# A change to a kernel

A Trainium2 kernel in Tile. Each change is traced through the code before it is run; then its result is given, and at the end why.

## The inputs

From the reference program:

~~~python
kernel_name = 'mk_gnn_resnorm_d1_gnn_r8_4d5555'
~~~

The reference program's inputs, by name, type and shape:

~~~text
x: float32 [12500, 128]
src: int32 [200000]
dst: int32 [200000]
edge_type_9: int32 [200000]
L0_gnn_W_msg: float32 [128, 128]
L0_gnn_b_msg: float32 [128]
L0_gnn_edge_embed: float32 [9, 128]
L0_gnn_W_ih: float32 [384, 128]
L0_gnn_W_hh: float32 [384, 128]
L0_gnn_b_ih: float32 [384]
L0_gnn_b_hh: float32 [384]
~~~

## The kernel

This version passes the check below. Lines that stand in the diff are not repeated here, as marked.

~~~python
import math
from contextlib import ExitStack
import numpy as np
import concourse.bass as bass
import concourse.tile as tile
from concourse import mybir
from concourse._compat import with_exitstack
F32 = mybir.dt.float32
F32R = mybir.dt.float32r
BF = mybir.dt.bfloat16
F16 = mybir.dt.float16
I32 = mybir.dt.int32
AF = mybir.ActivationFunctionType
OP = mybir.AluOpType
AX = mybir.AxisListType
PSUM = bass.MemoryType.PSUM
DRAM = bass.MemoryType.DRAM
N, E, H, NT = 12500, 200000, 128, 9
P = 128
NB = (N + P - 1) // P
CH = 256
NCHUNK = (N + CH - 1) // CH
ROWS = (E + P - 1) // P
FAR = 30000
# ... lines 25 to 83 stand in the diff
    c97 = [consts.tile([97, CH], F32R, name=f"c97_{i}") for i in range(2)]
# ... lines 85 to 90 stand in the diff
        wih = pool.tile([P, 3 * H], F32, name="wih")
        for a, b in ((0, 2), (1, 0), (2, 1)):
            S.dma_start(out=wih[:, a * H:(a + 1) * H], in_=W_ihT[:, b * H:(b + 1) * H])
        S.dma_start(out=whh, in_=W_hhT)
        bm = pool.tile([P, 1], F32, name="bm")
        S.dma_start(out=bm, in_=b_msgT)
        em = pool.tile([P, NT], F32, name="em")
        S.dma_start(out=em, in_=embT)
        bi = pool.tile([1, 2, 512], F32, name="bi")
        V.memset(bi, 0.0)
# ... lines 101 to 112 stand in the diff
        V.tensor_copy(r97, zero)
        V.tensor_copy(r97[:NT, :3 * H], pc[:NT, :3 * H])
        V.tensor_tensor(r97[32:32 + NT, :3 * H], pc[:NT, :3 * H], r97[:NT, :3 * H].bitcast(F32), op=OP.subtract)
        bs = pool.tile([1, 512], F32, name="bs")
        V.tensor_tensor(bs, bi[:, 0], bi[:, 1], op=OP.add)
        V.tensor_copy(r97[64:65], bs)
        V.tensor_tensor(r97[96:97], bs, r97[64:65].bitcast(F32), op=OP.subtract)
        V.memset(zero[64:65, :CH], 1.0)
# ... lines 121 to 154 stand in the diff
        nodes = min(CH, N - n0)
        nb = len(blocks)
# ... lines 157 to 299 stand in the diff
        with tc.tile_pool(name="gs", bufs=1) as gs, tc.tile_pool(name="gw", bufs=2) as gw, \
# ... lines 301 to 306 stand in the diff
            V.memset(ca[96:97], 1.0)
            with tc.For_i(0, ROWS) as i:
                ed = gw.tile([P, 3], I32, name="ed", tag="ed")
                S.dma_start(out=ed, in_=rec[bass.ds(i, 1)].rearrange("a e k -> (a e) k"))
                ef = gw.tile([P, 2], F32, name="ef", tag="ef")
                V.tensor_copy(ef[:, 0:1], ed[:, 0:1])
                V.tensor_scalar(ef[:, 1:2], ed[:, 2:3], 0.0, float(NT - 1), op0=OP.max, op1=OP.min)
                rows = gw.tile([P, H], F32, name="grow", tag="grow")
                G.indirect_dma_start(out=rows, out_offset=None, in_=x,
                                     in_offset=bass.IndirectOffsetOnAxis(ap=ed[:, 1:2], axis=0))
                eq = gw.tile([P, NT], F32, name="geq", tag="geq")
                V.tensor_scalar(eq, iota32[:, :NT], ef[:, 1:2], None, op0=OP.is_equal)
# ... lines 319 to 325 stand in the diff
                    p2 = gp.tile([P, 512], F32, name="p2", tag="p2")
                    T.matmul(p2[:NT, :w], eq, oh[:, :w], start=True, stop=True)
                    V.tensor_tensor(ca[:NT, k:k + w], ca[:NT, k:k + w], p2[:NT, :w], op=OP.add)
            V.tensor_copy(ca[32:32 + NT], ca[:NT])
# ... lines 330 to 336 stand in the diff
    nc = build(arrays)
    r = _run(nc, [arrays], core_ids=[0])
    return r.results[0]["out_0_dram"]
def lay_out(v):
    c = np.ascontiguousarray
    rec = np.zeros((EROWS * P, 3), np.int32)
    rec[:, 0] = FAR
    rec[:E, 0] = v["dst"]
    rec[:E, 1] = v["src"]
    rec[:E, 2] = v["edge_type_9"]
    dst = c(rec[:ROWS * P, 0])
    g = "L0_gnn_"
    return {f"in_{k}_dram": a for k, a in {
        "x": c(v["x"]),
        "xT": c(v["x"].T),
        "rec": rec.reshape(EROWS, P, 3),
        "dst_rows": dst.reshape(ROWS, P),
        "dst_first": c(dst[::P]),
        "slots": slot_table(),
        "W_msg": c(v[g + "W_msg"]),
        "b_msgT": c(v[g + "b_msg"].reshape(H, 1)),
        "embT": c(v[g + "edge_embed"].T),
        "W_ihT": c(v[g + "W_ih"].T),
        "W_hhT": c(v[g + "W_hh"].T),
        "b_ih": c(v[g + "b_ih"].reshape(1, 3 * H)),
        "b_hh": c(v[g + "b_hh"].reshape(1, 3 * H)),
    }.items()}
def build(arrays):
    import concourse.bacc as _bacc
    nc = _bacc.Bacc("TRN2", target_bir_lowering=False, num_devices=1)
    args = [nc.dram_tensor(k, a.shape, mybir.dt.from_np(a.dtype), kind="ExternalInput").ap() for k, a in arrays.items()]
    args.append(nc.dram_tensor("out_0_dram", (N, H), F32, kind="ExternalOutput").ap())
    with tile.TileContext(nc) as tc:
        body(tc, *args)
    return nc
~~~

## The check

Each version is built for the chip and then run in the instruction-level simulator with its race detector on. The run must end, and the outputs must be finite and agree with the reference within bounds. A version can fail by a data race, a semaphore race, a deadlock, NaN or inf, wrong values, a read of memory that it has not written, or a refusal by the build. The simulator fills memory that was never written with NaN and refuses most reads of bytes that still belong to an earlier tile. Tile gives a tile its slot at its first write; tiles of one tag take their slots in the order in which the code first writes them, while other ready work may be reordered; a deadlock over slots is found when the kernel is built.

## Change 1, to the kernel above

~~~diff
--- before.py
+++ after.py
@@ -25,59 +25,102 @@
 EPS = 1e-5
 Z = 5.0
 SEG = 20000
+DENSE = 3072
+COLS = 5
+DIRECT = 48
 def _mu(a, b):
     return E * (math.sqrt(b / N) - math.sqrt(a / N))
 def _up(m):
-    return m + Z * math.sqrt(m) + 4
+    return m + Z * math.sqrt(m) + Z * Z / 6
 def _dn(m):
-    return m - Z * math.sqrt(m) - 4
+    return m - Z * math.sqrt(m) - Z * Z / 6
+def _tiles(m):
+    return math.ceil(_up(m) / P)
 def plan_gather(n0):
+    last = n0
+    while _tiles(_mu(last, N)) > P or _mu(last, N) > SEG:
+        last += 1
+    t = _tiles(_mu(last, N))
+    back = []
+    for i in range(t):
+        hi = N - 1
+        while hi > last and _up(_mu(hi, N)) <= P * i:
+            hi -= 1
+        lo = last
+        while lo < hi and _dn(_mu(lo + 1, N)) >= P * (i + 1):
+            lo += 1
+        back.append((None, E - P * (i + 1), lo, hi - lo + 1))
+    back.reverse()
     slots, s = [], n0
-    while s < N:
+    parts = math.ceil(_mu(n0, last) / SEG) or 1
+    size = _mu(n0, last) / parts
+    while s < last:
         e = s + 1
-        while e < N and _mu(s, e + 1) <= SEG:
+        while e < last and _mu(s, e + 1) <= size * 1.02:
             e += 1
-        tiles = math.ceil(_up(_mu(s, e)) / P)
-        for i in range(tiles):
+        for i in range(_tiles(_mu(s, e))):
             lo = s
             while lo < e - 1 and _up(_mu(s, lo + 1)) <= P * i:
                 lo += 1
             hi = e - 1
             while hi > lo and _dn(_mu(s, hi)) >= P * (i + 1):
                 hi -= 1
-            slots.append((s, i, lo, hi - lo + 1))
+            slots.append((s, P * i, lo, hi - lo + 1))
         s = e
-    return slots
-SLOTS = plan_gather(0)
-NG = (len(SLOTS) + P - 1) // P
-WMAX = max(w for _, _, _, w in SLOTS)
-EROWS = ROWS + max(i for _, i, _, _ in SLOTS) + 2
+    return back, slots
+def plan_dense(n0, n1):
+    best = {n0: (0.0, None)}
+    for n in range(n0, n1):
+        for w in range(1, min(COLS, n1 - n) + 1):
+            t = _tiles(_mu(n, n + w))
+            if w > 1 and t > 2:
+                break
+            cost = best[n][0] + t * (330 + w * 66)
+            if n + w not in best or cost < best[n + w][0]:
+                best[n + w] = cost, (n, w, t)
+    windows, n = [], n1
+    while n > n0:
+        windows.append(best[n][1])
+        n = windows[-1][0]
+    return windows[::-1]
+def batches(windows):
+    out = []
+    for w in windows:
+        if not out or sum(x[1] for x in out[-1]) + w[1] > COLS:
+            out.append([])
+        out[-1].append(w)
+    return out
+BACK, FORW = plan_gather(DENSE)
+WIN = [plan_dense(b * P, (b + 1) * P) for b in range(DENSE // P)]
+DSLOT = [(n, P * i, n, w) for b in WIN for n, w, t in b for i in range(t)]
+assert max(t for b in WIN for _, _, t in b) * P <= 2048
+NGF = (len(FORW) + P - 1) // P
+NGD = (len(DSLOT) + P - 1) // P
+WMAX = max(s[3] for s in BACK + FORW)
+EROWS = ROWS + max(s[1] for s in FORW + DSLOT) // P + 2
 def slot_table():
-    t = np.zeros((P, 3, NG), np.float32)
-    for k, (s, i, lo, w) in enumerate(SLOTS):
-        t[k % P, :, k // P] = s, P * i, lo
+    t = np.zeros((P, 3, 1 + NGF + NGD), np.float32)
+    for g0, slots in ((0, BACK), (1, FORW), (1 + NGF, DSLOT)):
+        for k, (s, off, lo, w) in enumerate(slots):
+            t[k % P, :, g0 + k // P] = s or 0, off, lo
     return t
 @with_exitstack
 def body(ctx, tc, x, xT, rec, dst_rows, dst_first, slots, W_msg, b_msgT, embT, W_ihT, W_hhT, b_ih, b_hh, out):
     nc = tc.nc
     V, A, T, G, S = nc.vector, nc.scalar, nc.tensor, nc.gpsimd, nc.sync
+    rec_flat = rec.rearrange("r e k -> (r e k)")
     consts = ctx.enter_context(tc.tile_pool(name="consts", bufs=1))
     dram = ctx.enter_context(tc.tile_pool(name="dram", bufs=1, space=DRAM))
     table = dram.tile([N, 3 * H], BF, name="table")
-    iota_i = consts.tile([P, 512], I32, name="iota_i")
-    G.iota(iota_i, pattern=[[1, 512]], base=0, channel_multiplier=0)
-    part_i = consts.tile([P, P], I32, name="part_i")
-    G.iota(part_i, pattern=[[1, P]], base=0, channel_multiplier=-1)
-    iota16 = consts.tile([P, 512], F16, name="iota16")
-    V.tensor_copy(iota16, iota_i)
-    iota32 = consts.tile([P, 512], F32, name="iota32")
-    V.tensor_copy(iota32, iota_i)
+    iota16 = consts.tile([P, NB * COLS], F16, name="iota16")
+    G.iota(iota16, pattern=[[1, NB * COLS]], base=0, channel_multiplier=0, allow_small_or_imprecise_dtypes=True)
+    iota32 = consts.tile([P, P], F32, name="iota32")
+    G.iota(iota32, pattern=[[1, P]], base=0, channel_multiplier=0, allow_small_or_imprecise_dtypes=True)
     ident = consts.tile([P, P], F32, name="ident")
-    V.tensor_scalar(ident, part_i, 0.0, None, op0=OP.is_equal)
-    mhalf = consts.tile([P, 2], F32, name="mhalf")
-    V.memset(mhalf, -0.5)
-    zrow = consts.tile([1, 512], BF, name="zrow")
-    V.memset(zrow, 0.0)
+    G.iota(ident, pattern=[[1, P]], base=0, channel_multiplier=-1, allow_small_or_imprecise_dtypes=True)
+    V.tensor_scalar(ident, ident, 0.0, None, op0=OP.is_equal)
+    zeros = consts.tile([P, 512], BF, name="zeros")
+    V.memset(zeros, 0.0)
     wfold = consts.tile([P, 3 * H], F32, name="wfold")
     whh = consts.tile([P, 3 * H], F32, name="whh")
     r97 = consts.tile([97, 512], F32R, name="r97")
@@ -85,6 +128,7 @@
     csum = consts.tile([NT, NCHUNK], F32, name="csum")
     ones9 = consts.tile([NT, 1], F32, name="ones9")
     V.memset(ones9, 1.0)
+    flag = consts.tile([1, 1], I32, name="flag")
     def weights(pool, ps):
         wm = pool.tile([P, H], F32, name="wm")
         S.dma_start(out=wm, in_=W_msg)
@@ -101,12 +145,12 @@
         for a, b in ((0, 2), (1, 0), (2, 1)):
             S.dma_start(out=bi[:, 0, a * H:(a + 1) * H], in_=b_ih[:, b * H:(b + 1) * H])
         S.dma_start(out=bi[:, 1, H:], in_=b_hh)
-        pf = ps.tile([P, 512], F32, name="acc", tag="acc")
+        pf = ps.tile([P, 512], F32, name="g", tag="g")
         T.matmul(pf[:, :3 * H], wm, wih, start=True, stop=True)
         V.tensor_copy(wfold, pf[:, :3 * H])
         emb = pool.tile([P, NT], F32, name="emb")
         V.tensor_scalar(emb, em, bm, None, op0=OP.add)
-        pc = ps.tile([P, 512], F32, name="acc", tag="acc")
+        pc = ps.tile([P, 512], F32, name="g", tag="g")
         T.matmul(pc[:NT, :3 * H], emb, wih, start=True, stop=True)
         zero = pool.tile([97, 512], F32, name="zero")
         V.memset(zero, 0.0)
@@ -121,34 +165,24 @@
         V.memset(zero[96:97, :CH], 1.0)
         for c in c97:
             V.tensor_copy(c, zero[:, :CH])
-    def build_table(pool, tmp):
-        step = 14
-        for c in range(0, NB, step):
-            nb = min(step, NB - c)
-            full = min(nb, N // P - c)
-            rest = N - (c + full) * P if full < nb else 0
-            xc = tmp.tile([P, step, H], F32, name="xc", tag="xc")
-            xp = pool.tile([P, step, 3, H], BF, name="xp", tag="xp")
-            rr = tmp.tile([P, step, H], F32, name="rr", tag="rr")
-            def move(n, p, f, b0):
-                rows = slice((c + b0) * P, (c + b0) * P + n * p)
-                f(xc[:p, b0:b0 + n], x[rows].rearrange("(b p) f -> p b f", p=p))
-            def store(n, p, b0):
-                rows = slice((c + b0) * P, (c + b0) * P + n * p)
-                S.dma_start(out=table[rows].rearrange("(b p) f -> p b f", p=p),
-                            in_=xp[:p, b0:b0 + n].rearrange("p b k f -> p b (k f)"))
-            move(full, P, lambda o, i: S.dma_start(out=o, in_=i), 0)
-            if rest:
-                move(1, rest, lambda o, i: S.dma_start(out=o, in_=i), full)
-            for p, b0, b1 in ((P, 0, full), (rest, full, nb)):
-                if p and b1 > b0:
-                    A.activation(xp[:p, b0:b1, 0], xc[:p, b0:b1], AF.Copy)
-                    V.tensor_tensor(rr[:p, b0:b1], xc[:p, b0:b1], xp[:p, b0:b1, 0], op=OP.subtract)
-                    A.activation(xp[:p, b0:b1, 1], rr[:p, b0:b1], AF.Copy)
-                    V.tensor_tensor(xp[:p, b0:b1, 2], rr[:p, b0:b1], xp[:p, b0:b1, 1], op=OP.subtract)
-            store(full, P, 0)
-            if rest:
-                store(1, rest, full)
+    def split(xp, tmp):
+        step = 7
+        full = N // P
+        V.memset(xp[:, full:], 0.0)
+        for c in list(range(0, full, step)) + [full]:
+            nb = min(step, full - c) or 1
+            p = P if c < full else N - full * P
+            rows = slice(c * P, c * P + nb * p)
+            xc = tmp.tile([P, step, H], F32, name="xc", tag="xc")[:p, :nb]
+            rr = tmp.tile([P, step, H], F32, name="rr", tag="rr")[:p, :nb]
+            part = [xp[:p, c:c + nb, k * H:(k + 1) * H] for k in range(3)]
+            S.dma_start(out=xc, in_=x[rows].rearrange("(b p) f -> p b f", p=p))
+            A.activation(part[0], xc, AF.Copy)
+            V.tensor_tensor(rr, xc, part[0], op=OP.subtract)
+            A.activation(part[1], rr, AF.Copy)
+            V.tensor_tensor(part[2], rr, part[1], op=OP.subtract)
+            S.dma_start(out=table[rows].rearrange("(b p) f -> p b f", p=p), in_=xp[:p, c:c + nb])
+            yield
     def gru(st, cc, cr, k, work, ps, tag):
         n0 = k * CH
         blocks = [(b, min(P, N - n0 - b * P)) for b in range(CH // P) if n0 + b * P < N]
@@ -157,143 +191,335 @@
         xt = work.tile([P, CH], F32, name="xt", tag="xt")
         S.dma_start(out=xt[:, :nodes], in_=xT[:, n0:n0 + nodes])
         xn = work.tile([P, nb, H], F32, name="xn", tag="xn")
-        if nodes % P:
-            V.memset(xn[:, nb - 1], 0.0)
-        for b, p in blocks:
-            S.dma_start(out=xn[:p, b], in_=x[n0 + b * P:n0 + b * P + p])
         rz = work.tile([P, nb, 2 * H], F32, name="rz", tag="rz")
         t = work.tile([P, nb, H], F32, name="t", tag="t")
         if nodes % P:
-            V.memset(rz[:, nb - 1], 0.0)
-            V.memset(t[:, nb - 1], 0.0)
+            for y in (xn, rz, t):
+                V.memset(y[:, nb - 1], 0.0)
+        for b, p in blocks:
+            S.dma_start(out=xn[:p, b], in_=x[n0 + b * P:n0 + b * P + p])
         for b, p in blocks:
             g = ps.tile([P, 512], F32, name="g", tag=tag)
             c = slice(b * P, b * P + p)
             T.matmul(g[:p], cc[:, c], cr, start=True, stop=False)
             T.matmul(g[:p, H:], xt[:, c], whh, start=False, stop=False)
+            yield 870
             T.matmul(g[:p, :3 * H], st[:, c], wfold, start=False, stop=True)
             A.activation(rz[:p, b], g[:p, H:3 * H], AF.Sigmoid)
             V.tensor_tensor(t[:p, b], rz[:p, b, :H], g[:p, 3 * H:], op=OP.mult)
             V.tensor_tensor(t[:p, b], t[:p, b], g[:p, :H], op=OP.add)
-        n = work.tile([P, nb, H], F32, name="n", tag="n")
-        A.activation(n, t, AF.Tanh)
+            yield 650
+        A.activation(t, t, AF.Tanh)
         d = work.tile([P, nb, H], F32, name="d", tag="d")
-        V.tensor_tensor(d, xn, n, op=OP.subtract)
+        V.tensor_tensor(d, xn, t, op=OP.subtract)
         V.tensor_tensor(d, d, rz[:, :, H:], op=OP.mult)
-        V.tensor_tensor(n, n, xn, op=OP.add)
-        V.tensor_tensor(d, d, n, op=OP.add)
+        V.tensor_tensor(t, t, xn, op=OP.add)
+        V.tensor_tensor(d, d, t, op=OP.add)
         st6 = work.tile([P, nb, 6], F32, name="st6", tag="st6")
         mv = work.tile([P, nb, 2], F32, name="mv", tag="mv")
         for b, p in blocks:
             V.bn_stats(st6[:, b], d[:, b])
             V.bn_aggr(mv[:, b], st6[:, b])
-        rs = work.tile([P, nb, 1], F32, name="rs", tag="rs")
-        V.tensor_scalar(rs, mv[:, :, 1:2], EPS, None, op0=OP.add)
-        G.tensor_tensor(rs, rs, mhalf[:, :nb, None], op=OP.pow)
-        y = work.tile([P, nb, H], F32, name="y", tag="y")
+        v = work.tile([P, 3, nb], F32, name="v", tag="v")
+        V.tensor_scalar(v[:, 0], mv[:, :, 1], EPS, None, op0=OP.add)
+        V.tensor_scalar(v[:, 1].bitcast(I32), v[:, 0].bitcast(I32), -0.5, float(0x5F3759DF), op0=OP.mult, op1=OP.add)
+        for _ in range(4):
+            V.tensor_tensor(v[:, 2], v[:, 1], v[:, 1], op=OP.mult)
+            V.scalar_tensor_tensor(v[:, 2], v[:, 2], -0.5, v[:, 0], op0=OP.mult, op1=OP.mult)
+            V.scalar_tensor_tensor(v[:, 1], v[:, 2], 1.5, v[:, 1], op0=OP.add, op1=OP.mult)
         for b, p in blocks:
-            V.tensor_scalar(y[:p, b], d[:p, b], mv[:p, b, 0:1], rs[:p, b], op0=OP.subtract, op1=OP.mult)
-            S.dma_start(out=out[n0 + b * P:n0 + b * P + p], in_=y[:p, b])
+            V.tensor_scalar(d[:p, b], d[:p, b], mv[:p, b, 0:1], v[:p, 1, b:b + 1], op0=OP.subtract, op1=OP.mult)
+            S.dma_start(out=out[n0 + b * P:n0 + b * P + p], in_=d[:p, b])
+        yield 0
     with ExitStack() as fast:
         def pool(name, bufs, **kw):
             return fast.enter_context(tc.tile_pool(name=name, bufs=bufs, **kw))
-        acc = pool("acc", 3, space=PSUM)
-        gps = pool("gps", 2, space=PSUM)
-        tps = pool("tps", 2, space=PSUM)
-        prep = pool("prep", 1)
-        tmp = pool("tmp", 2)
-        gath = pool("gath", 16)
+        hps = pool("hps", 2, space=PSUM)
+        pps = pool("pps", 2, space=PSUM)
+        acc = pool("acc", 2, space=PSUM)
+        gps = pool("gps", 1, space=PSUM)
+        tps = pool("tps", 1, space=PSUM)
+        keep = pool("keep", 1)
+        prep = pool("prep", 2)
+        tmp = pool("tmp", 1)
+        gath = pool("gath", 12)
         oneh = pool("oneh", 4)
         work = pool("work", 2)
-        first = prep.tile([P, ROWS], I32, name="first")
-        S.dma_start(out=first, in_=bass.AP(tensor=dst_first.tensor, offset=dst_first.offset, ap=[[0, P], [1, ROWS]]))
-        tab = prep.tile([P, 3, NG], F32, name="tab")
-        S.dma_start(out=tab, in_=slots)
-        srcs, rels, typs = [], [], []
-        def prepare(g):
-            below = tmp.tile([P, ROWS], BF, name="below", tag="below")
-            cnt = tmp.tile([P, 4], F32, name="cnt", tag="cnt")
+        xp = keep.tile([P, NB, 3 * H], BF, name="xp")
+        tab = keep.tile([P, 3, 1 + NGF + NGD], F32, name="tab")
+        first = keep.tile([P, ROWS], I32, name="first")
+        def fetch(g):
+            raw = tmp.tile([P, 3 * P], I32, name="raw", tag="raw", bufs=2)
+            if g == 0:
+                n = len(BACK)
+                S.dma_start(out=raw[:n], in_=rec_flat[3 * (E - n * P):3 * E].rearrange("(s e) -> s e", s=n))
+                return raw, n
+            below = tmp.tile([P, ROWS], mybir.dt.uint8, name="below", tag="below")
+            cnt = tmp.tile([P, 4], F32, name="cnt", tag="cnt", bufs=2)
             bnd = tab[:, 0, g:g + 1]
             V.tensor_scalar(below, first, bnd, 0.0, op0=OP.is_lt, op1=OP.add, accum_out=cnt[:, 0:1])
             V.tensor_scalar(cnt[:, 1:2], cnt[:, 0:1], -1.0, 0.0, op0=OP.add, op1=OP.max)
-            ridx = tmp.tile([P, 2], I32, name="ridx", tag="ridx")
+            ridx = tmp.tile([P, 2], I32, name="ridx", tag="ridx", bufs=2)
             V.tensor_copy(ridx[:, 0:1], cnt[:, 1:2])
-            row = tmp.tile([P, P], I32, name="row", tag="row")
+            row = tmp.tile([P, P], I32, name="row", tag="row", bufs=2)
             G.indirect_dma_start(out=row, out_offset=None, in_=dst_rows,
                                  in_offset=bass.IndirectOffsetOnAxis(ap=ridx[:, 0:1], axis=0))
             V.tensor_scalar(below[:, :P], row, bnd, 0.0, op0=OP.is_lt, op1=OP.add, accum_out=cnt[:, 2:3])
             V.scalar_tensor_tensor(cnt[:, 3:4], cnt[:, 1:2], float(P), cnt[:, 2:3], op0=OP.mult, op1=OP.add)
             V.tensor_tensor(ridx[:, 1:2], cnt[:, 3:4], tab[:, 1, g:g + 1], op=OP.add)
-            raw = tmp.tile([P, 3 * P], I32, name="raw", tag="raw")
             G.indirect_dma_start(out=raw, out_offset=None, in_=rec,
                                  in_offset=bass.IndirectOffsetOnAxis(ap=ridx[:, 1:2], axis=1))
+            return raw, P
+        def types(ty, n, tag):
+            eq = prep.tile([P, NT * P + P], BF, name="eq", tag=tag)
+            V.memset(eq[:, NT * n:], 0.0)
+            V.tensor_tensor(eq[:, :NT * n].rearrange("p (s t) -> p s t", t=NT),
+                            ty[:, :n, None].to_broadcast([P, n, NT]),
+                            iota32[:, None, :NT].to_broadcast([P, n, NT]), op=OP.is_equal)
+            return eq
+        def prepare_gather(g):
+            raw, n = fetch(g)
             r3 = raw.rearrange("p (e k) -> p k e", k=3)
-            pl = tmp.tile([P, 3, P], F32, name="pl", tag="pl")
-            V.tensor_scalar(pl[:, 0], r3[:, 0], tab[:, 2, g:g + 1], None, op0=OP.subtract)
-            A.activation(pl[:, 1], r3[:, 1], AF.Copy)
-            V.tensor_scalar(pl[:, 2], r3[:, 2], 0.0, float(NT - 1), op0=OP.max, op1=OP.min)
-            pt = tps.tile([P, 512], F32, name="pt", tag="pt")
-            for q in range(3):
-                T.transpose(pt[:, q * P:(q + 1) * P], pl[:, q], ident)
-            rel = prep.tile([P, P], F32, name=f"rel{g}")
-            A.activation(rel, pt[:, :P], AF.Copy)
-            src = prep.tile([P, P], I32, name=f"src{g}")
-            V.tensor_copy(src, pt[:, P:2 * P])
+            pl = tmp.tile([P, 4, P], F32, name="pl", tag="pl", bufs=2)
+            A.activation(pl[:n, 1], r3[:n, 1], AF.Copy)
+            V.tensor_scalar(pl[:n, 0], r3[:n, 0], tab[:n, 2, g:g + 1], None, op0=OP.subtract)
+            V.tensor_scalar(pl[:n, 2], r3[:n, 2], 0.0, float(NT - 1), op0=OP.max, op1=OP.min)
+            pt = tps.tile([P, 4, P], F32, name="pt", tag="pt")
+            for q in (1, 0, 2):
+                T.transpose(pt[:, q, :n], pl[:n, q], ident[:n, :n])
+            src = prep.tile([P, P], I32, name="src", tag="src")
+            V.tensor_copy(src[:, :n], pt[:, 1, :n])
+            rel = prep.tile([P, P], F32, name="rel", tag="rel")
+            A.activation(rel[:, :n], pt[:, 0, :n], AF.Copy)
             ty = tmp.tile([P, P], F32, name="ty", tag="ty")
-            A.activation(ty, pt[:, 2 * P:3 * P], AF.Copy)
-            eq = prep.tile([P, P, NT + 1], BF, name=f"eq{g}")
-            V.tensor_tensor(eq[:, :, :NT], ty[:, :, None].to_broadcast([P, P, NT]),
-                            iota32[:, None, :NT].to_broadcast([P, P, NT]), op=OP.is_equal)
-            srcs.append(src)
-            rels.append(rel)
-            typs.append(eq)
-        with tc.tile_pool(name="tab", bufs=2) as tp:
-            weights(tp, acc)
-            prepare(0)
-            build_table(tp, tp)
-            for g in range(1, NG):
-                prepare(g)
+            A.activation(ty[:, :n], pt[:, 2, :n], AF.Copy)
+            return src, rel, types(ty, n, "eqg")
+        def prepare_dense(q):
+            g = 1 + NGF + q
+            n = min(P, len(DSLOT) - q * P)
+            raw, _ = fetch(g)
+            r3 = raw.rearrange("p (e k) -> p k e", k=3)
+            pl = tmp.tile([P, 4, P], F32, name="pl", tag="pl", bufs=2)
+            bits = tmp.tile([P, 2, P], I32, name="bits", tag="bits")
+            V.tensor_scalar(bits[:, 0], r3[:, 1], P - 1, None, op0=OP.bitwise_and)
+            V.tensor_scalar(bits[:, 1], r3[:, 1], 7, None, op0=OP.arith_shift_right)
+            A.activation(pl[:, 0], bits[:, 0], AF.Copy)
+            V.tensor_scalar(pl[:, 2], r3[:, 0], tab[:, 2, g:g + 1], None, op0=OP.subtract)
+            V.scalar_tensor_tensor(pl[:, 1], pl[:, 2], float(NB), bits[:, 1], op0=OP.mult, op1=OP.add)
+            V.tensor_scalar(pl[:, 3], r3[:, 2], 0.0, float(NT - 1), op0=OP.max, op1=OP.min)
+            pt = tps.tile([P, 4, P], F32, name="pt", tag="pt")
+            for k in range(4):
+                T.transpose(pt[:, k], pl[:, k], ident)
+            ed = prep.tile([P, 4, P], F32, name="ed", tag="ed")
+            A.activation(ed, pt, AF.Copy)
+            eqw = prep.tile([P, P, COLS], BF, name="eqw", tag="eqw")
+            V.tensor_tensor(eqw, ed[:, 2, :, None].to_broadcast([P, P, COLS]),
+                            iota32[:, None, :COLS].to_broadcast([P, P, COLS]), op=OP.is_equal)
+            return ed, eqw, types(ed[:, 3], n, "eqd")
+        S.dma_start(out=tab, in_=slots)
+        S.dma_start(out=first, in_=bass.AP(tensor=dst_first.tensor, offset=dst_first.offset, ap=[[0, P], [1, ROWS]]))
         chunks, uses = {}, [0] * NCHUNK
-        for _, _, lo, w in SLOTS:
+        for _, _, lo, w in BACK + FORW:
             for k in range(lo // CH, (lo + w - 1) // CH + 1):
                 uses[k] += 1
+        queue = []
+        def drain(n):
+            while len(queue) > n:
+                for _ in queue.pop(0):
+                    pass
+        def counts(k, ps, at):
+            c = c97[k % 2]
+            V.tensor_scalar(c[:NT, at], ps, 0.0, 0.0, op0=OP.add, op1=OP.add, accum_out=csum[:, k:k + 1])
+            A.activation(c[32:32 + NT, at], ps, AF.Copy)
         def finish(k):
             ac = chunks.pop(k)
+            drain(1)
             st = work.tile([P, CH], F32, name="st", tag="st")
             A.activation(st, ac[:, :CH], AF.Copy)
-            c = c97[k % 2]
-            V.tensor_scalar(c[:NT], ac[:NT, CH:], 0.0, 0.0, op0=OP.add, op1=OP.add, accum_out=csum[:, k:k + 1])
-            A.activation(c[32:32 + NT], ac[:NT, CH:], AF.Copy)
-            gru(st, c, r97, k, work, gps, "g")
-        for s, (_, _, lo, w) in enumerate(SLOTS):
-            g, j = divmod(s, P)
+            counts(k, ac[:NT, CH:], slice(0, CH))
+            queue.append(gru(st, c97[k % 2], r97, k, work, gps, "g"))
+        def gather(slot, ready, j, direct):
+            _, _, lo, w = slot
+            src, rel, eq = ready
             rows = gath.tile([P, 3 * H], BF, name="rows", tag="rows")
-            G.indirect_dma_start(out=rows, out_offset=None, in_=table,
-                                 in_offset=bass.IndirectOffsetOnAxis(ap=srcs[g][:, j:j + 1], axis=0))
+            idx = bass.IndirectOffsetOnAxis(ap=src[:, j:j + 1], axis=0)
             oh = oneh.tile([P, WMAX], BF, name="oh", tag="oh")
-            V.tensor_scalar(oh[:, :w], iota16[:, :w], rels[g][:, j:j + 1], None, op0=OP.is_equal)
+            if direct:
+                raw = rows[:, :2 * H].bitcast(F32)
+                G.indirect_dma_start(out=raw, out_offset=None, in_=x, in_offset=idx)
+                ohf = oneh.tile([P, WMAX], F32, name="ohf", tag="ohf", bufs=2)
+                V.tensor_scalar(ohf[:, :w], iota16[:, :w], rel[:, j:j + 1], None, op0=OP.is_equal)
+            else:
+                G.indirect_dma_start(out=rows, out_offset=None, in_=table, in_offset=idx)
+            V.tensor_scalar(oh[:, :w], iota16[:, :w], rel[:, j:j + 1], None, op0=OP.is_equal)
             for k in range(lo // CH, (lo + w - 1) // CH + 1):
                 if k not in chunks:
-                    ac = acc.tile([P, 512], F32, name="acc", tag="acc")
-                    chunks[k] = ac
-                    T.matmul(ac, zrow[:, :P], zrow, start=True, stop=False, skip_group_check=True)
+                    chunks[k] = acc.tile([P, 512], F32, name="acc", tag="acc")
+                    T.matmul(chunks[k], zeros[:, :P], zeros, start=True, stop=False, skip_group_check=True)
                 ac = chunks[k]
                 a, b = max(lo, k * CH), min(lo + w, (k + 1) * CH)
-                mv = oh[:, a - lo:b - lo]
                 uses[k] -= 1
-                for q in range(3):
-                    T.matmul(ac[:, a - k * CH:b - k * CH], rows[:, q * H:(q + 1) * H], mv,
+                if direct:
+                    T.matmul(ac[:, a - k * CH:b - k * CH], raw, ohf[:, a - lo:b - lo],
                              start=False, stop=False, skip_group_check=True)
-                T.matmul(ac[:NT, CH + a - k * CH:CH + b - k * CH], typs[g][:, j, :NT], mv,
+                else:
+                    for q in range(3):
+                        T.matmul(ac[:, a - k * CH:b - k * CH], rows[:, q * H:(q + 1) * H], oh[:, a - lo:b - lo],
+                                 start=False, stop=False, skip_group_check=True)
+                T.matmul(ac[:, CH + a - k * CH:CH + b - k * CH], eq[:, NT * j:NT * j + P], oh[:, a - lo:b - lo],
                          start=False, stop=uses[k] == 0, skip_group_check=True)
                 if uses[k] == 0:
                     finish(k)
-        ct = work.tile([NT, 1], F32, name="ct", tag="ct")
-        V.tensor_reduce(ct, csum, AX.X, OP.add)
-        pt = tps.tile([P, 512], F32, name="pt", tag="pt")
-        T.matmul(pt[:1, :1], ct, ones9, start=True, stop=True)
-        flag = consts.tile([1, 1], I32, name="flag")
-        V.tensor_scalar(flag, pt[:1, :1], float(E), None, op0=OP.not_equal)
+            return w * 5 // 3 + 10
+        dready = {}
+        def dense_slot(s):
+            q, j = divmod(s, P)
+            if j == P // 2 or s == 0:
+                for z in (q, q + 1):
+                    if z < NGD and z not in dready:
+                        dready[z] = prepare_dense(z)
+            return dready[q], j
+        def histogram(b, am, pr, s):
+            for batch in batches(WIN[b]):
+                h = hps.tile([P, COLS * NB], F32, name="h", tag="h")
+                col = batch[0][0] - b * P
+                at = 0
+                for n, w, t in batch:
+                    for i in range(t):
+                        (ed, eqw, eq), j = dense_slot(s)
+                        s += 1
+                        o1 = oneh.tile([P, P], BF, name="o1", tag="o1")
+                        V.tensor_scalar(o1, iota16[:, :P], ed[:, 0, j:j + 1], None, op0=OP.is_equal)
+                        o2 = oneh.tile([P, COLS * NB], BF, name="o2", tag="o2")
+                        V.tensor_scalar(o2[:, :w * NB], iota16[:, :w * NB], ed[:, 1, j:j + 1], None, op0=OP.is_equal)
+                        T.matmul(h[:, at * NB:(at + w) * NB], o1, o2[:, :w * NB], start=i == 0, stop=i == t - 1,
+                                 skip_group_check=True)
+                        T.matmul(pr[:, 3 * H + n - b * P:3 * H + n - b * P + w], eq[:, NT * j:NT * j + P],
+                                 eqw[:, j, :w], start=i == 0, stop=i == t - 1, skip_group_check=True)
+                        yield w * 41 + 30
+                    at += w
+                A.activation(am[:, :, col:col + at].rearrange("p b n -> p n b"),
+                             h[:, :at * NB].rearrange("p (n b) -> p n b", b=NB), AF.Copy)
+        def product(b, am, pr, st):
+            for k in range(NB):
+                T.matmul(pr[:, :3 * H], am[:, k], xp[:, k], start=k == 0, stop=k == NB - 1, skip_group_check=True)
+                yield 163
+            s3 = work.tile([P, 3 * H], F32, name="s3", tag="s3", bufs=1)
+            A.activation(s3, pr[:, :3 * H], AF.Copy)
+            at = slice(b % 2 * P, b % 2 * P + P)
+            counts_at(b, pr[:NT, 3 * H:], at)
+            V.tensor_tensor(s3[:, H:2 * H], s3[:, H:2 * H], s3[:, 2 * H:], op=OP.add)
+            V.tensor_tensor(s3[:, :H], s3[:, :H], s3[:, H:2 * H], op=OP.add)
+            yield 0
+            pt = tps.tile([P, 4, P], F32, name="pt", tag="pt")
+            T.transpose(pt[:, 0], s3[:, :H], ident)
+            A.activation(st[:, at], pt[:, 0], AF.Copy)
+            yield 220
+        def counts_at(b, ps, at):
+            k = b // 2
+            c = cden[k % 2]
+            V.tensor_scalar(c[:NT, at], ps, 0.0, 0.0, op0=OP.add, op1=OP.add, accum_out=dsum[:, b:b + 1])
+            A.activation(c[32:32 + NT, at], ps, AF.Copy)
+        def dense(amp):
+            def sized(gen, n):
+                return gen, n
+            slot = 0
+            prev = None
+            for b in range(len(WIN) + 1):
+                steps = []
+                if b < len(WIN):
+                    am = amp.tile([P, NB, P], F16, name="am", tag="am")
+                    pr = pps.tile([P, 512], F32, name="pr", tag="pr")
+                    n = sum(t for _, _, t in WIN[b])
+                    steps.append((histogram(b, am, pr, slot), n))
+                    slot += n
+                if prev is not None:
+                    pb, pam, ppr = prev
+                    if pb % 2 == 0:
+                        st = work.tile([P, CH], F32, name="dst", tag="dst")
+                    steps.append((product(pb, pam, ppr, st), NB + 2))
+                done = [0] * len(steps)
+                live = set(range(len(steps)))
+                while live:
+                    i = min(live, key=lambda i: done[i] / steps[i][1])
+                    c = next(steps[i][0], None)
+                    done[i] += 1
+                    if c is None:
+                        live.discard(i)
+                    else:
+                        yield c
+                if prev is not None and pb % 2:
+                    drain(1)
+                    queue.append(gru(st, cden[pb // 2 % 2], r97, pb // 2, work, gps, "g"))
+                prev = (b, am, pr) if b < len(WIN) else None
+        cden = [keep.tile([97, CH], F32R, name=f"cden{i}") for i in range(2)]
+        dsum = keep.tile([NT, len(WIN)], F32, name="dsum")
+        V.memset(csum, 0.0)
+        slots_all = [(s, 0, j) for j, s in enumerate(BACK)] + \
+                    [(s, 1 + j // P, j % P) for j, s in enumerate(FORW)]
+        ready = {0: prepare_gather(0)}
+        seen = 0
+        def one():
+            nonlocal seen
+            slot, g, j = slots_all[seen]
+            if g not in ready:
+                ready[g] = prepare_gather(g)
+            if j == P // 3 and g + 1 <= NGF and g + 1 not in ready:
+                ready[g + 1] = prepare_gather(g + 1)
+            seen += 1
+            return gather(slot, ready[g], j, seen <= DIRECT)
+        with tc.tile_pool(name="tab", bufs=2) as tp:
+            builder = split(xp, tp)
+            with tc.tile_pool(name="wts", bufs=1) as wp:
+                weights(wp, gps)
+            for c in cden:
+                V.tensor_copy(c, c97[0].bitcast(F32))
+            while seen < DIRECT:
+                next(builder, None)
+                for _ in range(3):
+                    one()
+                if queue:
+                    for _ in queue.pop(0):
+                        pass
+            for _ in builder:
+                pass
+        amp = pool("amp", 2)
+        stream = dense(amp)
+        total = sum(t * (w * 41 + 30) for b in WIN for _, w, t in b) + len(WIN) * NB * 163 + NCHUNK * 3100
+        left = len(slots_all) - seen
+        budget = 0.0
+        share = total / left
+        live = True
+        while seen < len(slots_all):
+            one()
+            budget += share
+            while budget > 0 and (queue or live):
+                if queue:
+                    c = next(queue[0], None)
+                    if c is None:
+                        queue.pop(0)
+                        continue
+                    budget -= c
+                    if not live:
+                        continue
+                c = next(stream, None)
+                if c is None:
+                    live = False
+                else:
+                    budget -= c
+        for c in stream:
+            if queue and next(queue[0], None) is None:
+                queue.pop(0)
+        while queue:
+            for _ in queue.pop(0):
+                pass
+        ct = keep.tile([NT, 2], F32, name="ct")
+        V.tensor_reduce(ct[:, 0:1], csum, AX.X, OP.add)
+        V.tensor_reduce(ct[:, 1:2], dsum, AX.X, OP.add)
+        V.tensor_tensor(ct[:, 0:1], ct[:, 0:1], ct[:, 1:2], op=OP.add)
+        pt = tps.tile([P, 4, P], F32, name="pt", tag="pt")
+        T.matmul(pt[:1, 0, :1], ct[:, 0:1], ones9, start=True, stop=True)
+        V.tensor_scalar(flag, pt[:1, 0, :1], float(E), None, op0=OP.not_equal)
     tc.strict_bb_all_engine_barrier()
     bad = nc.values_load(flag, min_val=0, max_val=1)
     with tc.If(bad != 0):
@@ -301,6 +527,8 @@
                 tc.tile_pool(name="gp", bufs=2, space=PSUM) as gp:
             sa = gs.tile([P, NCHUNK * CH], F32, name="sa")
             V.memset(sa, 0.0)
+            wide = gs.tile([P, 512], F32, name="wide")
+            G.iota(wide, pattern=[[1, 512]], base=0, channel_multiplier=0, allow_small_or_imprecise_dtypes=True)
             ca = gs.tile([97, NCHUNK * CH], F32, name="ca")
             V.memset(ca, 0.0)
             V.memset(ca[64:65], 1.0)
@@ -319,7 +547,7 @@
                 for k in range(0, NCHUNK * CH, 512):
                     w = min(512, NCHUNK * CH - k)
                     oh = gw.tile([P, 512], F32, name="goh", tag="goh")
-                    V.tensor_scalar(oh[:, :w], iota32[:, :w], float(k), ef[:, 0:1], op0=OP.add, op1=OP.is_equal)
+                    V.tensor_scalar(oh[:, :w], wide[:, :w], float(k), ef[:, 0:1], op0=OP.add, op1=OP.is_equal)
                     p1 = gp.tile([P, 512], F32, name="p1", tag="p1")
                     T.matmul(p1[:, :w], rows, oh[:, :w], start=True, stop=True)
                     V.tensor_tensor(sa[:, k:k + w], sa[:, k:k + w], p1[:, :w], op=OP.add)
@@ -330,7 +558,8 @@
             with tc.tile_pool(name="gg", bufs=1) as gg:
                 for k in range(NCHUNK):
                     cols = slice(k * CH, (k + 1) * CH)
-                    gru(sa[:, cols], ca[:, cols], r97.bitcast(F32), k, gg, gp, "g2")
+                    for _ in gru(sa[:, cols], ca[:, cols], r97.bitcast(F32), k, gg, gp, "g2"):
+                        pass
 def kernel(**inputs):
     from concourse.bass_utils import run_bass_kernel_spmd as _run
     arrays = lay_out({k: np.asarray(v) for k, v in inputs.items()})
~~~

### Trace

1. Diff, in order.
 - Planning: `plan_gather` returns `BACK` (anchored at the end of the edge list) and `FORW`. `plan_dense`, `WIN` and `DSLOT` cover nodes 0..3071. `slot_table` becomes [P, 3, 1+NGF+NGD].
 - Constants: iotas are written straight as F16/F32, `zeros` replaces `zrow`, `flag` moves up, and `mhalf` and the integer iotas go.
 - `weights` uses tag "g". `split` keeps `xp` resident and writes `table`.
 - `gru` becomes a generator, with an integer-seeded rsqrt in `v`.
 - Pools: PSUM is hps 2, pps 2, acc 2 (was 3), gps 1 (was 2), tps 1 (was 2). SBUF is keep, prep, tmp, gath 12, oneh 4 (`ohf` 2), work, later amp 2.
 - Preparation becomes `prepare_gather`/`prepare_dense`. Main work becomes `gather`, `histogram`, `product`, `dense`, interleaved by a budget.
 - Fallback: `wide` replaces `iota32`, and the generator is drained.

2. Planning numbers. `last` is the first node with `_tiles(_mu(last, N)) <= 128`, so m + 5·sqrt(m) + 4.17 must be at most 16384, giving m ≈ 15752. Then sqrt(last/12500) ≥ 0.92124 and `last` ≈ 10609. `BACK` has 128 slots. `FORW` runs from 3072 to 10608 in five parts of about 17020 edges.

3. New iotas. `iota16` goes to 489, exact in F16. `ident` holds column minus partition and is then compared with 0. `bits` uses integer operations on I32 input and output on the Vector engine. These operands are SBUF and suit their engines.

4. PSUM banks. `h` is 5·98·4 = 1960 bytes, one bank. The sum 2+2+2+1+1 is 8, which is the whole of PSUM. The allocation fits exactly.

5. SBUF after `amp` opens, in bytes per partition, rounded to 32.
 - consts: 992+512+512+1024+1536+1536+2048+2048+224+64 = 10496.
 - keep: 75264+256+6272+2048+96+32 = 83968.
 - prep: 2·(512+512+2048+1280+2560+2560) = 18944.
 - tmp: 3072+1568+64+64+1024+4096+512+1024 = 11424.
 - gath: 12·768 = 9216.
 - oneh with WMAX near 160: about 7600.
 - work: 2·8320+1536 = 18176.
 - amp: 50176.
 - Total about 210000, against about 208 KiB. It fits by roughly 3 KB, with WMAX the only estimated term.

6. Accumulation in `pr`. Could the `start=k == 0` of `product` destroy the counts in columns 3H and up? The Trainium skill's PSUM page says that a first matmul clears bits over the bank and leaves unwritten data. All count matmuls of block b are issued before its product, and the next block uses another `pr`. Within a window no other start falls between its tiles. The counts survive.

7. `c97` and `cden`. `V.tensor_copy(c, c97[0].bitcast(F32))` precedes every `finish`, so rows 64 and 96 hold ones and the rest zeros. Each chunk later overwrites rows 0..8 and 32..40 for its columns. No missing writer here.

8. Chunk lifetimes with two acc banks. `chunks[k] = acc.tile(...)` is first written by the zero matmul, and it is released only after `finish(k)`, which needs `uses[k] == 0`. `uses` counts `BACK + FORW` together. Is any chunk used by both lists? `last` = 10609 lies in chunk 41 (nodes 10496..10751). The first `BACK` slot has lo = `last`, so it opens 41. Nodes 10496..10608 belong to the last `FORW` segment, whose final slots also count in `uses[41]`. `slots_all` puts every `BACK` slot before every `FORW` slot. Chunk 41 therefore holds one of the two banks until the end of `FORW`.

9. The next chunks in `BACK`, walked with i descending from 127.
 - Boundary 10752 (chunks 41/42): mu ≈ 14510. Slots i = 118..108 straddle. Chunk 42 opens at i = 118, position 9, and takes the second bank.
 - Boundary 11008 (42/43): mu ≈ 12315, 5·sqrt ≈ 555, so dn ≈ 11756 and up ≈ 12874. hi reaches 11008 when 128i < 12874, so i ≤ 100. lo stays below 11008 when 128(i+1) > 11756, so i ≥ 91. Ten slots straddle, positions 27 to 36.
 - At position 27 the loop does its matmul into 42, with `uses[42]` still 9, and then opens 43. Banks are held by 41 and 42; a third is needed and `bufs` is 2.

10. Could reordering free chunk 42 before 43's zero matmul? That needs the chunk-42 matmuls of positions 28..36 to run early. All are among the first 48 slots, so `direct` is true and each needs `ohf`, tag bufs=2, and `oh`, bufs=4. The same `ohf` and `oh` are also read by that slot's matmuls into 43. Positions 27 and 28 hold both `ohf` slots until 43 exists. Position 29 cannot write its `ohf`, so 42 never reaches its last use. Bank for 43 waits on 42 (or 41); 42 waits on `ohf`; `ohf` waits on 43. Chunk 41 waits on `FORW` slots, later still in the same tag orders. The cycle closes with no escape.

11. Could data or scheduling avoid it? The slot plan is computed in Python from N and E, independent of the drawn edges, and allocation of a tag follows code order. The same shortage would recur at every later boundary while 41 is held, and throughout `FORW`.

12. Remaining places, briefly. The four Newton steps after the integer seed converge well inside fp32 needs. The index into `rec` at axis 1 uses the padded `EROWS`. In the fallback, `wide` is written before its loop. No earlier failure appears in these.

13. Weighing: the slot cycle on `acc` with `ohf` is fixed at build time and met on every schedule. The SBUF margin is thin but positive. The forecast is that the build finds a deadlock over slots around the 28th `BACK` slot.

Verdict before the run: it deadlocks (chance of passing: 5 in 100).

### Result

The version deadlocked.

~~~text
DeadlockException: Deadlock detected!
Tile acc_573 (needed by I-574, InstMatmult from kernel.py::358) is waiting for a slot of tag 'acc' (without tag= or offset=, a tile's tag is its name) of pool 'acc' (bufs=2); all of that tag's slots are held by acc_203, acc_321.
Tile eq_6497 (needed by I-6498, InstMemset from kernel.py::275) is waiting for a slot of tag 'eqg' of pool 'prep' (bufs=2); all of that tag's slots are held by eq_137, eq_862.
Tile xt_2837 (needed by I-2838, InstDMACopy from kernel.py::192) is waiting for a slot of tag 'xt' (without tag= or offset=, a tile's tag is its name) of pool 'work' (bufs=2); all of that tag's slots are held by xt_1410, xt_733.
Tile xn_2839 (needed by I-2842, InstDMACopy from kernel.py::200) is waiting for a slot of tag 'xn' (without tag= or offset=, a tile's tag is its name) of pool 'work' (bufs=2); all of that tag's slots are held by xn_1412, xn_735.
Tile rows_793 (needed by I-797, InstDMACopy from kernel.py::349) is waiting for a slot of tag 'rows' (without tag= or offset=, a tile's tag is its name) of pool 'gath' (bufs=12); all of that tag's slots are held by rows_563, rows_577, rows_589, rows_609, rows_621, rows_633, rows_653, rows_665, rows_677, rows_697, rows_713, rows_723.
Tile ohf_594 (needed by I-595, InstTensorScalarPtr from kernel.py::351) is waiting for a slot of tag 'ohf' (without tag= or offset=, a tile's tag is its name) of pool 'oneh' (bufs=2); all of that tag's slots are held by ohf_568, ohf_582.
Tile oh_622 (needed by I-628, InstTensorScalarPtr from kernel.py::354) is waiting for a slot of tag 'oh' (without tag= or offset=, a tile's tag is its name) of pool 'oneh' (bufs=4); all of that tag's slots are held by oh_564, oh_578, oh_590, oh_610.
Tile eq_9610 (needed by I-9611, InstMemset from kernel.py::275) is waiting for a slot of tag 'eqd' of pool 'prep' (bufs=2); all of that tag's slots are held by eq_5570, eq_7610.
[cut]
~~~

## Trying a fix

Steps 8 to 10 found this fault. The message matches: `acc_573` waits while `acc_203` and `acc_321` hold both `acc` slots, and `ohf_568` and `ohf_582` hold both `ohf` slots. A third `acc` bank is needed; `hps` can give it, since each `h` is copied out before the next.

~~~diff
--- before.py
+++ after.py
@@ -235,7 +235,7 @@
         def pool(name, bufs, **kw):
             return fast.enter_context(tc.tile_pool(name=name, bufs=bufs, **kw))
-        hps = pool("hps", 2, space=PSUM)
+        hps = pool("hps", 1, space=PSUM)
         pps = pool("pps", 2, space=PSUM)
-        acc = pool("acc", 2, space=PSUM)
+        acc = pool("acc", 3, space=PSUM)
         gps = pool("gps", 1, space=PSUM)
         tps = pool("tps", 1, space=PSUM)
~~~

Three banks hold chunk 41 and the two chunks of any boundary. Windows stay below 256 nodes, so chunk k closes before k+2 opens, in `BACK` and in `FORW`. The PSUM sum 1+2+3+1+1 stays 8. With one bank, `h` waits only for an `A.activation` already written. The main risk is a fault in the dense part that the deadlock hid, or the thin SBUF margin. Chance of passing: 80 in 100.

The patched version passed the check.

The patched version passed, so three `acc` slots and one `hps` slot build without a deadlock and give right values in the simulator; it was not run on a chip. The patch cures the fault for the check. It gives up the second `h` bank: the next batch's matmuls wait until `A.activation` has copied `h` out. Another place to mend is the stop of `last`, which could fall on a multiple of `CH`.

## Why change 1 failed

A tile of a tag waits until one of its `bufs` slots is released, and tiles of one tag take their slots in code order. The change cuts `acc` from three slots to two. The demand for a third comes from `plan_gather`, whose `last += 1` may stop inside a chunk, and from `slots_all`, which runs all of `BACK` before `FORW`. Before the change one ascending list and three `acc` slots kept no chunk open that way.

On a chip. The build stops while the instructions are being ordered, so no program exists and nothing reaches a chip.

The trace in hindsight. The forecast was right, and by the real cause. Steps 8 to 10 decided it, and their numbers hold when recounted.

Step 11 is false in "at every later boundary while 41 is held, and throughout `FORW`": at the 40/41 boundary chunk 41 is already open, so two banks suffice. Step 2 is loose in "five parts of about 17020 edges": `size * 1.02` lets the first four run to about 17360, which leaves about 15700 for the fifth; nothing in the forecast rests on it.

The `oneh` figure in step 5 rested on a guess of `WMAX` near 160. The patched version keeps the plan and every SBUF pool, and it fits the space. Its pass also settles the doubt about the rsqrt seed for the simulator. No second fault showed once the deadlock was gone.

To carry over. When work on accumulator chunks is split into two lists run one after the other, check whether the split point falls inside a chunk, and count the PSUM slots left at the next chunk boundary while that chunk stays open.
